# A change to a kernel

A Trainium2 kernel in raw Bass. Each change is traced through the code before it is run; then its result is given, and at the end why.

## The inputs

From the reference program:

~~~python
kernel_name = 'mk_gnn_preln_d2_gnn_r8_d3d61d'
~~~

The reference program's inputs, by name, type and shape:

~~~text
x: float32 [1250, 1024]
src: int32 [20000]
dst: int32 [20000]
edge_weight: float32 [20000]
L0_gnn_wenc: float32 [500, 1024]
L0_gnn_benc: float32 [500]
L0_gnn_wdec: float32 [1024, 500]
L0_gnn_bdec: float32 [1024]
L0_gnn_conv_weight: float32 [500, 500]
L0_gnn_lin_weight: float32 [500, 500]
L1_gnn_W: float32 [1024, 1024]
L1_gnn_b: float32 [1024]
~~~

## The kernel

This version passes the check below. Parts that the changes do not touch are left out, as marked.

~~~python
from contextlib import ExitStack
import concourse.bass as bass
from concourse import mybir
ALU = mybir.AluOpType
ACT = mybir.ActivationFunctionType
AX = mybir.AxisListType.X
F32 = mybir.dt.float32
F32R = mybir.dt.float32r
F16 = mybir.dt.float16
BF16 = mybir.dt.bfloat16
I32 = mybir.dt.int32
N = 1250
E = 20000
DIM = 1024
EMB = 500
PB = 125
NB = 10
FB = 4
KB = 8
NG = 5
GN = 250
# ... lines 22 to 42 left out
R1 = 5984
RA = R1 + 13120
A_SLOT = 10016
RC = RA + NG * A_SLOT
RH = RC + 25024
H_SLOT = 8000
RW = RH + NG * H_SLOT
RZ = RW + 32000
Z_SLOT = 16000
RN = RZ + 2 * Z_SLOT
RX = RN + 4064
# ... lines 54 to 59 stand in the diff
        self.by = by
        self.events = list(events)
        self.values = {e: (i + 1) * by for i, e in enumerate(self.events)}
        self.n = 0
    def at(self, *event):
        return self.sem, self.values[event]
    def up(self, *event):
        assert self.events[self.n] == event, (self.events[self.n], event)
        self.n += 1
        return self.sem, self.by
class Steps:
# ... lines 71 to 73 left out
    def up(self):
        self.n += 1
        return self.sem, 1
    def now(self):
        return self.sem, self.n
def f32(ap):
    return ap.bitcast(F32)
def build(nc, x, src, dst, ew, dst_s, sd_rows, w_rows, wenc, benc, conv, lin, wdec, W, b, out):
# ... lines 82 to 84 left out
    def signal(name, events, by=1):
        return Signal(sem(name), events, by)
    def at(name, offset, shape, dt):
        return nc.alloc_sbuf_tensor_at(name, shape, dt, offset=SBUF0 + offset)
# ... lines 89 to 109 left out
    col = {name: small(name, [128, NB], F32, 4) for name in
# ... lines 111 to 160 left out
    oulo = [at("oulo_0", R1, [128, FB, GN], F32R)] + hlo[:NG - 1]
    ouhi = [at("ouhi_0", R1 + 4000, [128, FB, GN], F32R)] + hhi[:NG - 1]
    wd32 = at("wd32", RA, [128, FB, DIM], F32)
    wdlo = at("wdlo", RA, [128, FB, DIM], F32R)
    wdhi = at("wdhi", RA + 2 * A_SLOT, [128, FB, DIM], F32R)
    x1 = at("x1", RW, [128, NB, DIM], F32)
    ghi = [at(f"ghi_{i}", RG + i * 4096, [128, DIM], F16) for i in range(NB)]
    glo = [at(f"glo_{i}", RG + i * 4096 + 2048, [128, DIM], F16) for i in range(NB)]
# ... lines 169 to 182 stand in the diff
    ge_f = at("ge_f", RX + 15296, [128, 5, CH], F32)
    gz = at("gz", RX + 18496, [128, 512], BF16)
    ge_i = at("ge_i", R1, [128, 2, CH], I32)
    ge_w = at("ge_w", R1 + 1280, [128, CH], F32)
# ... lines 187 to 197 stand in the diff
    SPLIT = 4 * GN // WD // BATCH
    def hot_tile(i):
        return i % NHOT if i < SPLIT else (2, 0)[(i - SPLIT) % 2]
# ... lines 201 to 203 left out
    hots = [[] for _ in SLOTS]
# ... lines 205 to 208 left out
    assert [i for h in hots for i in h] == list(range(NBATCH))
# ... lines 210 to 217 left out
    turns = {}
    for g in range(NG):
        for fo in range(FB):
# ... lines 221 to 231 stand in the diff
        return 5 - h if k in (1, 3) else 6 + h
    def agg_bank(g, fo):
        return (g * FB + fo) % 6
    def dec_bank(k, c):
        return (2 * k + c) % 6
    def one(n):
        return [(i,) for i in range(n)]
    GF = [(g, f) for g in range(NG) for f in range(FB)]
    KC = [(k, c) for k in range(NB) for c in range(2)]
# ... lines 241 to 244 left out
    d_gat = [signal(f"d_gat{i}", [()], 16) for i in range(4)]
    d_cv = signal("d_cv", [()], 16)
    d_lin = signal("d_lin", [()], 16)
# ... lines 248 to 257 stand in the diff
    spread = signal("spread", [()])
    counted = signal("counted", one(2))
    row_ok = signal("row_ok", one(2))
# ... lines 261 to 314 left out
    wdlo_ok = signal("wdlo_ok", one(FB))
    dec_done = signal("dec_done", KC)
    x1_ok = signal("x1_ok", KC)
    ve_ok = signal("ve_ok", one(NB))
    sqk_ok = signal("sqk_ok", one(NB))
    nb2_ok = signal("nb2_ok", one(NB))
    ghi_ok = signal("ghi_ok", one(NB))
# ... lines 322 to 335 stand in the diff
    g_sums = signal("g_sums", [(k, what) for k in range(NB) for what in ("sum", "turn0", "turn1")])
    g_take = signal("g_take", [(k, what) for k in range(NB) for what in ("lo", "turn0", "turn1")])
    g_put = signal("g_put", one(NB), 16)
    g_dq = signal("g_dq", [()])
    clt_in = [signal(f"clt_in{i}", [("v", k) for k in range(i, NB, 2)] + [("u", u) for u in range(NG)], 16)
              for i in range(2)]
    clt_used = signal("clt_used", [("v", k) for k in range(NB)] + [("u", u) for u in range(NG)])
    vs, As, gs = Steps(sem("vector_step")), Steps(sem("scalar_step")), Steps(sem("general_step"))
    def sync(q):
# ... lines 345 to 380 left out
        q.dma_start(dinv_d[0].rearrange("(k p) -> p k", p=PB), col["dinv"][0:PB, :],
# ... lines 382 to 384 left out
        q.wait_ge(*d_dinv.at())
        q.dma_start(dinv_row[0:PB, :], dinv_d.to_broadcast([PB, N])).then_inc(*d_drow.up())
        q.wait_ge(*agg_done.at(1, FB - 1))
# ... lines 388 to 394 stand in the diff
                        ).then_inc(*clt_in[i].up(*event))
        with q.If(general > 0):
            for k in range(NB):
# ... lines 398 to 425 stand in the diff
        p.affine_select(out=identf[:, :], in_=identf[:, :], compare_op=ALU.not_equal, fill=1.0, base=0,
                        pattern=[[-1, 128]], channel_multiplier=1).then_inc(*made_p.up("identf"))
        p.iota(thr[:, :], [[WD * HW, 2]], base=0, channel_multiplier=WD,
               allow_small_or_imprecise_dtypes=True).then_inc(*made_p.up("thr"))
        for g in range(NG - 1):
# ... lines 431 to 456 left out
        p.memset(f32(ouhi[0][:, 0, :]), 1.0).then_inc(*one_row0.up())
        p.wait_ge(*A_put.at(NU - 1))
        p.wait_ge(*made_v.at("loops"))
# ... lines 460 to 481 stand in the diff
        def count_samples(i):
            if i == 0:
                a.wait_ge(*spread.at())
# ... lines 485 to 487 left out
            a.activation(junk[0:HW], ps_all[0:HW, 0:5, 0:500], ACT.Sign, scale=-1.0, bias=thr_half[0:HW, i:i + 1],
# ... lines 489 to 497 left out
        def wenc_hi(f):
            a.wait_ge(*d_we[f].at())
            a.activation(wehi[f][:, :, :], we32[f][:, :, :], ACT.Copy).then_inc(*whi_a.up(f))
# ... lines 501 to 523 left out
        def adj_evac(u):
            bank = 3 + u % 3
# ... lines 526 to 531 left out
        def conv_evac_hi(k):
            a.wait_ge(*conv_done.at(k))
            a.activation(h2hi[0:PB, k, :], ps[(NE + k) % 3][0:PB, 0:EMB], ACT.Copy).then_inc(*h2hi_ok.up(k))
# ... lines 535 to 545 left out
        for s, slot in enumerate(SLOTS):
# ... lines 547 to 588 left out
            if s in (17, 18):
                js = slice(2 * s - 34, 2 * s - 32)
                a.wait_ge(*d_cv.at())
                a.activation(cvhi[:, js, :], cv32[:, js, :], ACT.Copy).then_inc(*cvhi_ok.up(s - 17))
            if s == 19:
                a.wait_ge(*d_lin.at())
                a.activation(lnhi[:, :, :], ln32[:, :, :], ACT.Copy).then_inc(*lnhi_ok.up())
            if slot[0] == "conv":
                conv_evac_hi(slot[1])
        def split_A(g, s0):
# ... lines 599 to 604 left out
            a.activation(Ahi[g % 2][0:PB, s0:s0 + 5, :], A32[g][0:PB, s0:s0 + 5, :], ACT.Copy).then_inc(*ahi_ok.up(g, s0))
        def agg_evac(g, fo):
# ... lines 607 to 609 left out
            a.activation(ouhi[g][0:PB, fo, :], ps[agg_bank(g, fo)][0:PB, 0:GN], ACT.Copy).then_inc(*ouhi_ok.up(g, fo))
# ... lines 611 to 616 left out
        def turn_put(g, fo, n, k, js):
            bank = 6 + n
# ... lines 619 to 626 left out
        for g in range(NG):
            for fo in range(FB):
# ... lines 629 to 634 left out
                if g == NG - 1:
                    if fo == 0:
                        a.wait_ge(*d_wd.at())
                    a.activation(wdhi[:, fo, :], wd32[:, fo, :], ACT.Copy).then_inc(*wdhi_ok.up(fo))
                for n, (k, js) in enumerate(turns.get((g, fo), ())):
                    turn_put(g, fo, n, k, js)
            if g == 0:
                a.wait_ge(*dr_ok.at())
                a.activation(col["sq"][0:PB, :], col["dr"][0:PB, :], ACT.Sqrt).then_inc(*sq_ok.up())
        for half in range(2):
            a.wait_ge(*turned.at("d", half))
# ... lines 646 to 649 left out
            ins.then_inc(*ct_ok.up("d", half))
        def norm2_root(k):
            a.wait_ge(*ve_ok.at(k))
            a.activation(col["sq"][0:PB, k:k + 1], col["ve"][0:PB, k:k + 1], ACT.Sqrt).then_inc(*sqk_ok.up(k))
        def norm2_apply(k):
            kw = dict(scale=col["sc2"][0:PB, k:k + 1], bias=col["nb2"][0:PB, k:k + 1])
            a.wait_ge(*nb2_ok.at(k))
            a.activation(ghi[k][0:PB, :], x1[0:PB, k, :], ACT.Relu, **kw).then_inc(*ghi_ok.up(k))
            for c in range(2):
                if k >= 2:
# ... lines 660 to 688 stand in the diff
        v.memset(col["vx"][:, :], 0.0).then_inc(*vs.up())
        zeros = vs.now()
        v.wait_ge(*made_p.at("thr"))
        v.tensor_scalar(thr_half[:, :], thr[:, :], 0.5, None, ALU.subtract).then_inc(*made_v.up("thr_half"))
# ... lines 693 to 703 left out
        def find_windows(t):
            v.wait_ge(*counted.at(t))
            v.tensor_scalar(cnt[0:HW, t:t + 1], cnt[0:HW, t:t + 1], 0.5, NSAMP / 2 - 1.0, ALU.mult, ALU.add).then_inc(*vs.up())
            v.wait_ge(*vs.now())
            v.tensor_scalar(row_i[0:HW, t:t + 1], cnt[0:HW, t:t + 1], 0.0, None, ALU.max).then_inc(*row_ok.up(t))
        def with_eps(c0, c1, scale=1.0):
            return v.tensor_scalar(col["ve"][0:PB, c0:c1], mv[0:PB, c0:c1, 1], scale, EPS, ALU.mult, ALU.add)
        def norm_step(n):
            c0, c1 = NORMS[n]
            cs = slice(c0, c1)
# ... lines 714 to 719 left out
            elif c0 < 6:
                with_eps(c0, c0 + 1).then_inc(*vs.up())
                with_eps(c0 + 1, c1, 1.0 / DIM).then_inc(*vs.up())
            else:
                with_eps(c0, c1, 1.0 / DIM).then_inc(*vs.up())
            v.wait_ge(*vs.now())
            v.tensor_scalar(y.bitcast(I32), var.bitcast(I32), -0.5, float(0x5F3759DF), ALU.mult, ALU.add).then_inc(*vs.up())
            for new in (y, y, d):
                v.wait_ge(*vs.now())
                v.tensor_tensor(t, y, y, ALU.mult).then_inc(*vs.up())
                v.wait_ge(*vs.now())
                v.scalar_tensor_tensor(t2, t, -0.5, var, ALU.mult, ALU.mult).then_inc(*vs.up())
                v.wait_ge(*vs.now())
                ins = v.scalar_tensor_tensor(new, t2, 1.5, y, ALU.add, ALU.mult)
                ins.then_inc(*(rstd_ok.up(n) if new is d else vs.up()))
            v.wait_ge(*rstd_ok.at(n))
            v.scalar_tensor_tensor(col["nb"][0:PB, cs], mv[0:PB, cs, 0], -1.0, d, ALU.mult, ALU.mult).then_inc(*norm_ok.up(n))
        def z_lo(k):
            g, i = divmod(k, 2)
            for h in range(2):
                o_ap = zlo[g % 2][:, 4 * h:4 * h + 4, i * PB:i * PB + PB]
# ... lines 741 to 744 left out
        def wenc_lo(f):
            v.wait_ge(*(whi_a if f else whi_p).at(f))
            v.tensor_tensor(welo[f][:, :, :], we32[f][:, :, :], f32(wehi[f][:, :, :]), ALU.subtract).then_inc(*wlo_ok.up(f))
# ... lines 748 to 752 left out
        def hot_batch(i):
# ... lines 754 to 769 left out
            v.wait_ge(*vs.now())
# ... lines 771 to 777 left out
        def edge_keys():
            src_i = sdw[0:HW, :, 0, :]
            K = [k[0:HW] for k in kf]
            v.wait_ge(*d_gat[0].at())
            v.wait_ge(*d_gat[2].at())
            v.tensor_scalar(K[1], src_i, 1.0 / PB, -0.496, ALU.mult, ALU.add).then_inc(*vs.up())
# ... lines 784 to 786 left out
            v.tensor_scalar(K[3], K[1], MAGIC, None, ALU.add).then_inc(*vs.up())
# ... lines 788 to 791 left out
            v.tensor_scalar(K[1], K[3], MAGIC, None, ALU.subtract).then_inc(*vs.up())
            v.wait_ge(*vs.now())
            v.scalar_tensor_tensor(kb[0:HW, 0], K[1], -float(PB), K[0], ALU.mult, ALU.add).then_inc(*key_ok.up("s"))
            v.tensor_tensor(K[4], K[1], K[2], ALU.add).then_inc(*vs.up())
            v.wait_ge(*vs.now())
            v.tensor_copy(kb[0:HW, 1], K[4]).then_inc(*key_ok.up("key"))
            v.tensor_scalar(K[3], K[4], 0.0, None, ALU.is_ge).then_inc(*vs.up())
            v.wait_ge(*vs.now())
            v.scalar_tensor_tensor(K[5], K[4], float(KEYS), K[3], ALU.is_lt, ALU.mult).then_inc(*vs.up())
            v.wait_ge(*vs.now())
            v.tensor_reduce(got[0:HW, :], K[5].rearrange("p a e -> p (a e)"), AX, ALU.add).then_inc(*key_ok.up("got"))
        def edge_weights():
            K = [k[0:HW] for k in kf]
# ... lines 805 to 875 left out
        with v.If(general > 0):
# ... lines 877 to 896 left out
            for k in range(NB):
# ... lines 898 to 914 left out
                for bk, c0, c1 in BANKS:
                    v.tensor_copy(C[0:PB, k, c0:c1], ps[bk][0:PB, 0:c1 - c0]).then_inc(*gs.up())
                    v.wait_ge(*gs.now())
# ... lines 918 to 921 left out
                v.tensor_reduce(col["degx"][0:PB, k:k + 1], lo, AX, ALU.add).then_inc(*gs.up())
                for half in range(2):
                    view = ps[6 + half][0:PB, :].bitcast(F16).rearrange("p (j c) -> p j c", c=128)[:, :, 0:PB]
                    v.wait_ge(*g_sums.at(k, f"turn{half}"))
                    if k:
                        v.wait_ge(*g_put.at(k - 1))
                    v.tensor_copy(g_clt[0:PB, 5 * half:5 * half + 5, :], view[:, 0:5, :]).then_inc(*g_take.up(k, f"turn{half}"))
            v.wait_ge(*g_put.at(NB - 1))
            v.wait_ge(*g_take.at(NB - 1, "turn1"))
            v.wait_ge(*gs.now())
# ... lines 932 to 937 left out
        def split_A(g, s0):
            v.wait_ge(*ahi_ok.at(g, s0))
            v.tensor_tensor(Alo[g][0:PB, s0:s0 + 5, :], A32[g][0:PB, s0:s0 + 5, :], f32(Ahi[g % 2][0:PB, s0:s0 + 5, :]),
                            ALU.subtract).then_inc(*alo_ok.up(g, s0))
# ... lines 942 to 947 left out
        for g in range(NG):
            for fo in range(FB):
# ... lines 950 to 952 left out
                if g == 0:
                    for k in range(fo * 4 + 1, min(NB, fo * 4 + 4), 2):
                        v.wait_ge(*diagC.at(k))
                        v.tensor_reduce(col["deg"][0:PB, k:k + 1], C[0:PB, k, :], AX, ALU.add).then_inc(*deg_v.up(k))
                if g == 1:
                    if fo == 0:
                        v.wait_ge(*d_drow.at())
                    for k in range(3 * fo, min(NB, 3 * fo + 3)):
                        if k:
                            v.wait_ge(*va_ok.at(k - 1))
                        v.tensor_tensor_reduce(vjunk[0:PB, :], C[0:PB, k, :], dinv_row[0:PB, :], 1.0, 0.0, ALU.mult, ALU.add,
                                               col["va"][0:PB, k:k + 1]).then_inc(*va_ok.up(k))
                if g == NG - 1:
                    v.wait_ge(*wdhi_ok.at(fo))
                    v.tensor_tensor(wdlo[:, fo, :], wd32[:, fo, :], f32(wdhi[:, fo, :]), ALU.subtract).then_inc(*wdlo_ok.up(fo))
            if g == 0:
# ... lines 969 to 971 left out
                v.tensor_tensor(deg, col["deg"][0:PB, :], col["degx"][0:PB, :], ALU.add).then_inc(*dr_ok.up())
                v.wait_ge(*sq_ok.at())
                v.reciprocal(y, col["sq"][0:PB, :]).then_inc(*vs.up())
                v.wait_ge(*vs.now())
                v.tensor_tensor(t, y, y, ALU.mult).then_inc(*vs.up())
                v.wait_ge(*vs.now())
                v.tensor_tensor(t2, t, deg, ALU.mult).then_inc(*vs.up())
                v.wait_ge(*vs.now())
                v.tensor_scalar(t, t2, -0.5, 1.5, ALU.mult, ALU.add).then_inc(*vs.up())
                v.wait_ge(*vs.now())
                v.tensor_tensor(col["dinv"][0:PB, :], t, y, ALU.mult).then_inc(*dinv_ok.up())
                v.wait_ge(*dinv_ok.at())
                v.tensor_scalar(col["dsc"][0:PB, :], col["dinv"][0:PB, :], 1.0 / GSCALE, None, ALU.mult).then_inc(*vs.up())
        dsc_ready = vs.now()
        with v.If(general > 0):
            v.wait_ge(*ct_ok.at("d", 1))
            v.memset(ps[7][0:PB, 0:32], 0.0).then_inc(*gs.up())
            v.tensor_scalar(col["dr"][0:PB, :], col["dinv"][0:PB, :], GSCALE, None, ALU.mult).then_inc(*gs.up())
            for j in range(3):
                v.wait_ge(*gs.now())
                ins = v.tensor_copy(dq[0:PB, :, j], col["dr"][0:PB, :])
                if j < 2:
                    ins.then_inc(*gs.up())
                    v.wait_ge(*gs.now())
                    v.tensor_tensor(col["dr"][0:PB, :], col["dr"][0:PB, :], dq[0:PB, :, j], ALU.subtract).then_inc(*gs.up())
# ... lines 997 to 999 left out
            v.tensor_reduce(col["dr"][0:PB, :], ps[7][0:PB, 0:30].rearrange("p (k j) -> p k j", j=3), AX, ALU.add
                            ).then_inc(*gs.up())
            v.wait_ge(*gs.now())
            v.tensor_scalar(col["vx"][0:PB, :], col["dr"][0:PB, :], 1.0 / GSCALE, None, ALU.mult).then_inc(*gs.up())
            v.wait_ge(*gs.now())
        v.wait_ge(*va_ok.at(NB - 1))
        v.tensor_tensor(col["vx"][0:PB, :], col["va"][0:PB, :], col["vx"][0:PB, :], ALU.add).then_inc(*vs.up())
        v.wait_ge(*vs.now())
        v.tensor_tensor(col["vb"][0:PB, :], col["vx"][0:PB, :], col["dinv"][0:PB, :], ALU.mult).then_inc(*vs.up())
# ... lines 1009 to 1015 stand in the diff
            v.wait_ge(*x1_ok.at(k, c))
            return v.bn_stats(stats[0:PB, k, c, :], x1[0:PB, k, 512 * c:512 * c + 512])
        def norm2_step(k, n):
            ks = slice(k, k + 1)
            y, t, t2, var, r, s2 = (col[name][0:PB, ks] for name in ("ry", "rt", "rt2", "ve", "rstd", "sc2"))
            if n == 0:
                v.wait_ge(*sqk_ok.at(k))
                v.reciprocal(y, col["sq"][0:PB, ks]).then_inc(*vs.up())
            else:
                v.wait_ge(*step_done[0])
            if n == 1:
                v.tensor_tensor(t, y, y, ALU.mult).then_inc(*vs.up())
            if n == 2:
                v.tensor_tensor(t2, t, var, ALU.mult).then_inc(*vs.up())
            if n == 3:
                v.tensor_scalar(t, t2, -0.5, 1.5, ALU.mult, ALU.add).then_inc(*vs.up())
            if n == 4:
                v.tensor_tensor(r, t, y, ALU.mult).then_inc(*vs.up())
            if n == 5:
                v.tensor_scalar(s2, r, col["dinv"][0:PB, ks], GSCALE, ALU.mult, ALU.mult).then_inc(*vs.up())
# ... lines 1036 to 1040 left out
        for k in range(NB):
# ... lines 1042 to 1057 left out
            v.wait_ge(*vs.now())
            with_eps(k, k + 1).then_inc(*ve_ok.up(k))
        for n in range(7):
            norm2_step(NB - 1, n)
        k = NB - 1
        for c in range(2):
            cs = slice(512 * c, 512 * c + 512)
# ... lines 1065 to 1092 stand in the diff
        def mm_loaded(o_ap, lhsT, rhs, stop):
            return t.add_instruction(mybir.InstMatmult(
                name=nc.get_next_instruction_name(), engine=mybir.EngineType.PE,
                ins=[t.lower_ap(rhs), t.lower_ap(lhsT, for_matmul_weights=True)], outs=[t.lower_ap(o_ap)],
                start_tensor_calc=False, stop_tensor_calc=stop, tile_size=(128, 128), tile_position=(0, 0), ldweights=False))
        def turn_z(k):
# ... lines 1099 to 1101 left out
            for h in range(2):
                if k != 1:
                    t.wait_ge(*relu_a.at(k, h))
                if k > 1:
                    t.wait_ge(*zlo_ok.at({2: 0, 3: 1, 4: 2}.get(k, k - 1), h))
# ... lines 1107 to 1113 left out
        def slot_bank(s):
            if s >= 3:
                b4 = SLOTS[s - 3]
                t.wait_ge(*(hhi_ok.at(*b4[1:]) if b4[0] == "enc" else h2lo_ok.at(b4[1])))
            return ps[s % 3]
        def enc(s, ws):
            g, f = SLOTS[s][1:]
            i = g % 2
            o_ap = slot_bank(s)[0:PB, 0:GN]
# ... lines 1123 to 1144 left out
        def first_hi(f):
            o_ap = slot_bank(f)[0:PB, 0:GN]
# ... lines 1147 to 1155 left out
        def conv_block(s, ws):
# ... lines 1157 to 1159 left out
            o_ap = slot_bank(s)[0:PB, 0:EMB]
            if k == 0:
                t.wait_ge(*cvhi_ok.at(1))
            for j in range(FB):
                L, H = hlo[g][0:PB, j, n0:n0 + PB], hhi[g][0:PB, j, n0:n0 + PB]
# ... lines 1165 to 1178 left out
        def adj_window(w):
# ... lines 1180 to 1187 left out
            S, bank = s_hot[r][:, q, :, g], ps[3 + u % 3]
# ... lines 1189 to 1197 left out
        for _ in range(WARM):
# ... lines 1199 to 1229 left out
        def count_again():
# ... lines 1231 to 1234 left out
            for k in range(NB):
# ... lines 1236 to 1241 left out
                mm(ps[bk][0:PB, c0:c0 + PB], identb[0:PB, 0:PB], identb[0:PB, 0:PB], False, False).then_inc(g_empty, 1)
# ... lines 1243 to 1255 left out
                for half in range(2):
# ... lines 1257 to 1259 left out
                    ins.then_inc(*g_sums.up(k, f"turn{half}"))
        def agg_lin(g, fo):
# ... lines 1262 to 1268 left out
            o_ap, fs = ps[n % 6][0:PB, 0:GN], slice(fo * PB, fo * PB + PB)
            if n == 0:
                t.wait_ge(*lnhi_ok.at())
            for j in range(FB):
                H, L = hhi[g][0:PB, j, :], hlo[g][0:PB, j, :]
# ... lines 1274 to 1278 left out
        def agg_edges(g, fo):
            o_ap, fs = ps[agg_bank(g, fo)][0:PB, 0:GN], slice(fo * PB, fo * PB + PB)
# ... lines 1281 to 1295 left out
        def aggregate():
# ... lines 1297 to 1311 left out
            for half in range(2):
# ... lines 1313 to 1316 left out
                ins.then_inc(*turned.up("d", half))
# ... lines 1318 to 1325 left out
        def decode():
            for k in range(NB):
                for c in range(2):
                    m = 2 * k + c
                    t.wait_ge(*(x1_ok.at(*KC[m - 6]) if m >= 6 else oulo_ok.at(*GF[18 + m if m < 2 else 12 + m])))
                    g, i = divmod(k, 2)
                    ns, cs = slice(i * PB, i * PB + PB), slice(512 * c, 512 * c + 512)
                    o_ap = ps[dec_bank(k, c)][0:PB, 0:512]
                    for j in range(FB):
                        K = PB + 1 if j == 0 else PB
                        H, L = ouhi[g][0:K, j, ns], oulo[g][0:PB, j, ns]
# ... lines 1337 to 1343 left out
                        mm(o_ap, H, wdlo[0:K, j, cs], False, False)
                        ins = mm(o_ap, L, wdhi[0:PB, j, cs], False, j == FB - 1)
                    ins.then_inc(*dec_done.up(k, c))
        def bank_of(item):
            b4, bank = before8[item], bank8[item]
# ... lines 1349 to 1355 stand in the diff
            ks = slice(k * 128, (k + 1) * 128)
            if u == 0:
                t.wait_ge(*ghi_ok.at(d))
            mm(o_ap, ghi[d][0:PB, ks], ct, d == 0, False)
            if u == 0:
                t.wait_ge(*(glo_p.at(d, 1) if d < NB - 1 else glo_v.at(d, 1)))
            return mm(o_ap, glo[d][0:PB, ks], ct, False, d == NB - 1)
# ... lines 1363 to 1373 left out
        def u_group(u, extra):
            if u == 0:
                for ks in (range(0, 6), range(6, 8)):
                    banks = {k: bank_of(("u", u, k)) for k in ks}
                    for d in range(NB - 1):
                        for k in ks:
                            u_mm(k, banks[k], u, d)
                    if extra:
                        u_extra(u, ks, banks)
                    for k in ks:
                        u_mm(k, banks[k], u, NB - 1).then_inc(*u_done.up(u, k))
                return
            for k in range(KB):
                bank = bank_of(("u", u, k))
                for d in range(NB - 1):
                    u_mm(k, bank, u, d)
# ... lines 1390 to 1421 stand in the diff
                degrees_extra()
            decode()
            t.wait_ge(*ct_ok.at("d", 1))
            u_and_w(extra)
        with t.If(general == 0):
            second_half(False)
        for done in (agg_done, turned, dec_done, u_done, w_done):
# ... lines 1429 to 1432 left out
    with nc.Block() as block:
        @block.sync
        def _(eng):
            sync(eng)
        @block.gpsimd
        def _(eng):
            gpsimd(eng)
        @block.scalar
        def _(eng):
            scalar(eng)
        @block.vector
        def _(eng):
            vector(eng)
        @block.tensor
        def _(eng):
# ... lines 1448 to 1450 left out
def _layout(x, src, dst, edge_weight, L0_gnn_wenc, L0_gnn_benc, L0_gnn_wdec, L0_gnn_bdec, L0_gnn_conv_weight,
            L0_gnn_lin_weight, L1_gnn_W, L1_gnn_b):
    import numpy as np
    x, src, dst, ew, wenc, benc, wdec, bdec, conv, lin, W, b = (np.asarray(a) for a in (
# ... lines 1455 to 1466 left out
    laid = {
        "x": pad_rows(x.reshape(NB, PB, DIM), 1),
        "src": src, "dst": dst, "ew": ew,
        "dst_s": dst[::STEP].reshape(5, 500),
        "sd_rows": np.concatenate([windows(src, 0), windows(dst, 8191)], axis=1),
        "w_rows": windows(ew, 0),
        "wenc": wenc.reshape(FB, PB, KB, 128).transpose(0, 3, 2, 1),
        "benc": benc.reshape(FB, PB).T,
# ... lines 1475 to 1481 stand in the diff
def kernel(**inputs):
    import concourse.bacc as _bacc
    from concourse import mybir as _mybir
# ... lines 1485 to 1487 left out
    for name, a in _layout(**inputs).items():
# ... lines 1489 to 1494 left out
~~~

## The check

Each version is built for the chip and then run in the instruction-level simulator with its race detector on. The run must end, and the outputs must be finite and agree with the reference within bounds. A version can fail by a data race, a semaphore race, a deadlock, NaN or inf, wrong values, a read of memory that it has not written, or a refusal by the build. The simulator fills memory that was never written with NaN and refuses most reads of bytes that still belong to an earlier tile.

## Change 1, to the kernel above

~~~diff
--- before.py
+++ after.py
@@ -54,6 +54,13 @@
 RG = RW + NB * 4096
 RB = RG + NB * 4096
 REND = 225152
+QUART = 8192
+UNIT = 2016
+RFREE = R1 + 7 * QUART
+ORDER = (5, 2, 1, 6, 3, 4, 7)
+TERMS = {5: ((0, 0, -1), (0, 1, 1)), 2: ((1, 0, 1), (1, 1, -1)), 1: ((0, 0, 1), (1, 1, 1)), 6: ((1, 1, 1),),
+         3: ((0, 1, 1), (1, 1, 1)), 4: ((0, 0, 1), (1, 0, 1)), 7: ((0, 0, 1),)}
+FINAL = ((3, 0, 1), (3, 1, 1), (4, 1, 0), (7, 0, 0))
 class Signal:
     def __init__(self, sem, events, by=1):
         self.sem = sem
@@ -169,14 +176,23 @@
     bb = at("bb", RB, [128, DIM], F32)
     t32o = [RB + 4096, RB + 6144, R1 + 8192, R1 + 10240]
     t32 = [at(f"t32_{i}", t32o[i], [128, 512], F32) for i in range(4)]
-    wp = [RA + 2 * A_SLOT + 16384 + i * 4096 for i in range(3)] + [RH + 4 * H_SLOT, R1, R1 + 4096]
-    wp += [R1 + 8192 + i * 4096 for i in range(10)]
-    assert R1 + 8192 + 40960 <= RA + 2 * A_SLOT + 16384 and wp[2] + 4096 <= RC and RB + 8192 <= REND
-    W32 = [at(f"W32_{t}", wp[2 * t], [128, DIM], F32) for t in range(KB)]
-    Wlo = [at(f"Wlo_{t}", wp[2 * t], [128, DIM], F32R) for t in range(KB)]
-    Whi = [at(f"Whi_{t}", wp[2 * t + 1], [128, DIM], F32R) for t in range(KB)]
-    Uhi = [at(f"Uhi_{i}", RH + i * 16000, [128, KB, GN], F32R) for i in range(2)]
-    Ulo = [at(f"Ulo_{i}", RH + i * 16000 + 8000, [128, KB, GN], F32R) for i in range(2)]
+    U32 = [at(f"U32_{u}", RH + u * H_SLOT, [128, KB, GN], F32) for u in range(NG)]
+    Ulo = [at(f"Ulo_{u}", RH + u * H_SLOT, [128, KB, GN], F32R) for u in range(NG)]
+    RQ = RFREE + 3 * UNIT
+    raw_at = {"B11": R1, "B22": R1 + QUART, "B12": R1 + 2 * QUART, "B21": R1 + 3 * QUART, "S1": R1 + 4 * QUART,
+              "S6": R1 + 5 * QUART, "S7": R1 + 6 * QUART}
+    B32 = {name: at(f"{name}_32", o, [128, 4, 512], F32) for name, o in raw_at.items()}
+    B_OF = {5: "B22", 2: "B11", 1: "S1", 6: "S6", 3: "B12", 4: "B21", 7: "S7"}
+    Blo = {m: at(f"Blo_{m}", raw_at[B_OF[m]], [128, 4, 512], F32R) for m in ORDER}
+    bhi_at = {5: RW, 2: RW + QUART, 1: RW + 2 * QUART, 6: RW + 3 * QUART, 3: RW + 4 * QUART, 4: RQ, 7: RQ + QUART}
+    Bhi = {m: at(f"Bhi_{m}", bhi_at[m], [128, 4, 512], F32R) for m in ORDER}
+    late = [RFREE + i * UNIT for i in range(3)] + [RQ + 2 * QUART + i * UNIT for i in range(4)]
+    s_at = {5: RB, 2: RB + UNIT, 1: late[4], 6: late[5], 7: late[6]}
+    S32 = {m: at(f"S32_{m}", o, [128, 4, PB], F32) for m, o in s_at.items()}
+    Slo = {m: at(f"Slo_{m}", o, [128, 4, PB], F32R) for m, o in s_at.items()}
+    Shi = [at(f"Shi_{i}", o, [128, 4, PB], F32R) for i, o in enumerate([RB + 2 * UNIT, RB + 3 * UNIT] + late[:4])]
+    x1b = at("x1b", RG, [128, NB, DIM], F32)
+    assert late[6] + UNIT <= RH and RB + 4 * UNIT <= REND
     gi_d = at("gi_d", RX, [128, N], F32)
     go_d = at("go_d", RX + 5024, [128, 4, N], BF16)
     go_s = at("go_s", RX + 15040, [128, 128], BF16)
@@ -187,11 +203,13 @@
     ge_b = at("ge_b", R1 + 1920, [128, CH], BF16)
     g_clo = at("g_clo", R1 + 2560, [128, NB, PB], F16)
     g_clt = at("g_clt", R1 + 5120, [128, NB, PB], F16)
-    clt = [at("clt_0", RH + 4 * H_SLOT + 4096, [128, NB, PB], F16), at("clt_1", RB + 4096, [128, NB, PB], F16)]
+    clt = [at(f"clt_{i}", RFREE + i * 2528, [128, NB, PB], F16) for i in range(2)]
+    assert RFREE + 2 * 2528 <= RC
     ps_all = ctx.enter_context(nc.psum_tensor("ps", [128, 8, 512], F32))
     ps = [ps_all[:, i, :] for i in range(8)]
     rows_d = nc.dram_tensor("rows_scratch", (2, N), F32).ap()
     dinv_d = nc.dram_tensor("dinv_scratch", (1, N), F32).ap()
+    x1_d = nc.dram_tensor("x1_scratch", (NB, PB, DIM), F32).ap()
     clo_d = nc.dram_tensor("clo_scratch", (NB, PB, NB * PB), F16).ap()
     SLOTS = [("enc", g, f) for g in range(NG) for f in range(FB)] + [("conv", k) for k in range(NB)]
     NE = NG * FB
@@ -221,11 +239,7 @@
             if (2, 2) <= (g, fo) <= (4, 1):
                 turns[g, fo] = [chunks.pop(0) for _ in range(2) if chunks]
     assert not chunks
-    SEQ = [("u", 0, k) for k in range(KB)] + [("u", 1, k) for k in range(KB)]
-    for u in range(NG):
-        SEQ += [("w", 2 * u + half, c) for half in range(2) for c in range(2)]
-        if u + 2 < NG:
-            SEQ += [("u", u + 2, k) for k in range(KB)]
+    SEQ = [("u", u, k) for u in range(NG) for k in range(KB)] + [("w", u, m) for u in range(NG) for m in ORDER]
     bank8 = {item: (2 + n) % 8 for n, item in enumerate(SEQ)}
     before8 = {item: SEQ[n - 8] if n >= 8 else None for n, item in enumerate(SEQ)}
     def turn_bank(k, h):
@@ -248,10 +262,11 @@
     d_dinv = signal("d_dinv", [()], 16)
     d_drow = signal("d_drow", [()], 16)
     d_wd = signal("d_wd", [()], 16)
-    d_x1 = [signal(f"d_x1_{k}", [()], 16) for k in range(NB)]
+    d_x1 = [signal(f"d_x1_{k}", [("x",), ("biased",)], 16) for k in range(NB)]
+    d_away = signal("d_away", one(NB), 16)
     d_bb = signal("d_bb", [()], 16)
-    d_W = [signal(f"d_W{t}", [()], 16) for t in range(KB)]
-    d_out = signal("d_out", [(k, c, i) for k, c in KC for i in range(2)], 16)
+    d_B = {name: signal(f"d_{name}", [()], 16) for name in ("B22", "B11", "B12", "B21")}
+    d_out = signal("d_out", [(u, half, c, i) for u in range(NG) for _, half, c in FINAL for i in range(2)], 16)
     made_p = signal("made_p", [("identf0",), ("identf",), ("thr",), ("iota",)])
     made_v = signal("made_v", [("ones",), ("thr_half",), ("identh",), ("identb",), ("loops",)])
     d16_ok = signal("d16_ok", [()])
@@ -322,14 +337,20 @@
     t32_ok = signal("t32_ok", KC)
     glo_p = signal("glo_p", [(k, c) for k in range(NB - 1) for c in range(2)])
     glo_v = signal("glo_v", [(NB - 1, c) for c in range(2)])
-    Whi_ok = signal("Whi_ok", one(KB))
-    Wlo_ok = signal("Wlo_ok", one(KB))
     u_done = signal("u_done", [e[1:] for e in SEQ if e[0] == "u"])
-    uhi_ok = signal("uhi_ok", [e[1:] for e in SEQ if e[0] == "u"])
-    ulo_ok = signal("ulo_ok", [e[1:] for e in SEQ if e[0] == "u"])
-    w_done = signal("w_done", KC)
+    u_put = signal("u_put", [e[1:] for e in SEQ if e[0] == "u"])
     bias_ok = signal("bias_ok", one(NB))
-    out_ok = signal("out_ok", KC)
+    Bsum_ok = signal("Bsum_ok", [(m,) for m in (1, 6, 7, 3, 4)])
+    Bhi_ok = signal("Bhi_ok", [(m,) for m in ORDER])
+    Blo_ok = signal("Blo_ok", [(m,) for m in ORDER])
+    W_SEQ = [e[1:] for e in SEQ if e[0] == "w"]
+    S_ok = signal("S_ok", [(u, m) for u in range(NG) for m in (5, 2, 1, 6, 7)])
+    Shi_ok = signal("Shi_ok", W_SEQ)
+    Slo_ok = signal("Slo_ok", W_SEQ)
+    w_done = signal("w_done", W_SEQ)
+    term_ok = signal("term_ok", [(u, m, n) for u, m in W_SEQ for n in range(len(TERMS[m]))])
+    def last_term(u, m):
+        return term_ok.at(u, m, len(TERMS[m]) - 1)
     g_made = signal("g_made", one(2))
     g_in = signal("g_in", one(3), 16)
     g_full, g_empty = sem("g_full"), sem("g_empty")
@@ -388,7 +409,7 @@
         q.dma_start(wd32[:, :, :], wdec).then_inc(*d_wd.up())
         q.wait_ge(*agg_done.at(NG - 1, FB - 1))
         for k in range(NB):
-            q.dma_start(x1[:, k, :], x[k]).then_inc(*d_x1[k].up())
+            q.dma_start(x1[:, k, :], x[k]).then_inc(*d_x1[k].up("x"))
         q.dma_start(bb[0:PB, :], b.to_broadcast([PB, DIM])).then_inc(*d_bb.up())
         def load_clt(i, *event):
             q.dma_start(clt[i][0:PB].rearrange("p a c -> p (a c)"), clo_d[event[-1] * 2 + i if event[0] == "u" else event[-1]]
@@ -398,28 +419,30 @@
                 if k >= 2:
                     q.wait_ge(*clt_used.at("v", k - 2))
                 load_clt(k % 2, "v", k)
-        def load_W(t):
-            q.dma_start(W32[t][:, :], W[t]).then_inc(*d_W[t].up())
-        load_W(0)
-        load_W(1)
-        q.wait_ge(*dec_done.at(1, 1))
-        load_W(2)
         q.wait_ge(*dec_done.at(NB - 1, 1))
         q.wait_ge(*glo_p.at(NB - 2, 1))
         q.wait_ge(*glo_v.at(NB - 1, 1))
-        for t in range(3, KB):
-            load_W(t)
+        for name, load in d_B.items():
+            q.dma_start(B32[name][:, :, :], W[int(name[1]) - 1, int(name[2]) - 1]).then_inc(*load.up())
+        for k in range(NB):
+            q.wait_ge(*bias_ok.at(k))
+            q.dma_start(x1_d[k], x1[0:PB, k, :]).then_inc(*d_away.up(k))
         with q.If(general > 0):
             for u in range(NG):
                 for i in range(2):
                     q.wait_ge(*(clt_used.at("u", u - 1) if u else clt_used.at("v", NB - 1)))
                     load_clt(i, "u", u)
-        for k, c in KC:
-            q.wait_ge(*out_ok.at(k, c))
-            cs = slice(512 * c, 512 * c + 512)
-            for i, (r0, r1) in enumerate(((0, 120), (120, PB))):
-                q.dma_start(out[k * PB + r0:k * PB + r1, cs], x1[r0:r1, k, cs]).then_inc(*d_out.up(k, c, i))
-        q.wait_ge(*d_out.at(NB - 1, 1, 1))
+        q.wait_ge(*u_done.at(NG - 1, KB - 1))
+        for k in range(NB):
+            q.wait_ge(*d_away.at(k))
+            q.dma_start(x1b[0:PB, k, :], x1_d[k]).then_inc(*d_x1[k].up("biased"))
+        for u in range(NG):
+            for m, half, c in FINAL:
+                k, cs = 2 * u + half, slice(512 * c, 512 * c + 512)
+                q.wait_ge(*term_ok.at(u, m, [t[:2] for t in TERMS[m]].index((half, c))))
+                for i, (r0, r1) in enumerate(((0, 120), (120, PB))):
+                    q.dma_start(out[k * PB + r0:k * PB + r1, cs], x1b[r0:r1, k, cs]).then_inc(*d_out.up(u, half, c, i))
+        q.wait_ge(*d_out.at(NG - 1, 0, 0, 1))
     def gpsimd(p):
         p.memset(identf[:, :], 0.0).then_inc(*made_p.up("identf0"))
         p.wait_ge(*made_p.at("identf0"))
@@ -460,22 +483,46 @@
         for k in range(NB):
             d_ap = C[0:PB, k, k * PB:(k + 1) * PB]
             p.tensor_tensor(d_ap, d_ap, loops[0:PB, 0:PB], ALU.add).then_inc(*diagC.up(k))
-        def split_W(t):
-            p.wait_ge(*Whi_ok.at(t))
-            p.tensor_tensor(Wlo[t][:, :], W32[t][:, :], f32(Whi[t][:, :]), ALU.subtract).then_inc(*Wlo_ok.up(t))
         for k in range(NB - 1):
             for c in range(2):
                 p.wait_ge(*t32_ok.at(k, c))
                 cs = slice(512 * c, 512 * c + 512)
                 p.tensor_tensor(glo[k][0:PB, cs], t32[(2 * k + c) % 4][0:PB, :], ghi[k][0:PB, cs], ALU.subtract
                                 ).then_inc(*glo_p.up(k, c))
-            if k == 1:
-                split_W(0)
-                split_W(1)
-            if k == 3:
-                split_W(2)
-        for t in range(3, KB):
-            split_W(t)
+        def quarter(u, i, j):
+            return U32[u][:, 4 * j:4 * j + 4, i * PB:i * PB + PB]
+        def row_sum(u, m):
+            one_of, other, op = {5: ((0, 0), (0, 1), ALU.add), 2: ((1, 0), (1, 1), ALU.add), 1: ((0, 0), (1, 1), ALU.add),
+                                 6: ((1, 0), (0, 0), ALU.subtract), 7: ((0, 1), (1, 1), ALU.subtract)}[m]
+            if u:
+                p.wait_ge(*w_done.at(u - 1, m))
+            p.tensor_tensor(S32[m][:, :, :], quarter(u, *one_of), quarter(u, *other), op).then_inc(*S_ok.up(u, m))
+        def row_lo(u, m):
+            i = {3: 0, 4: 1}.get(m)
+            of = S32[m][:, :, :] if i is None else quarter(u, i, i)
+            o_ap = Slo[m][:, :, :] if i is None else Ulo[u][:, 4 * i:4 * i + 4, i * PB:i * PB + PB]
+            p.wait_ge(*Shi_ok.at(u, m))
+            p.tensor_tensor(o_ap, of, f32(Shi[W_SEQ.index((u, m)) % 6][:, :, :]), ALU.subtract).then_inc(*Slo_ok.up(u, m))
+        p.wait_ge(*Blo_ok.at(3))
+        p.wait_ge(*bias_ok.at(NB - 1))
+        for u in range(NG):
+            p.wait_ge(*u_put.at(u, KB - 1))
+            row_sum(u, 5)
+            row_sum(u, 2)
+            row_lo(u, 5)
+            if u == 0:
+                row_lo(u, 2)
+                p.wait_ge(*u_done.at(NG - 1, KB - 1))
+                row_sum(u, 1)
+                row_sum(u, 6)
+            else:
+                row_sum(u, 1)
+                row_lo(u, 2)
+                row_sum(u, 6)
+            row_lo(u, 1)
+            row_sum(u, 7)
+            for m in (6, 3, 4, 7):
+                row_lo(u, m)
     def scalar(a):
         a.wait_ge(*made_v.at("ones"))
         a.activation(col["sq"][:, 0:1], onesf[:, 0:1], ACT.Sigmoid)
@@ -660,29 +707,53 @@
                     a.wait_ge(*glo_p.at(k - 2, c))
                 a.activation(t32[(2 * k + c) % 4][0:PB, :], x1[0:PB, k, 512 * c:512 * c + 512], ACT.Relu, **kw
                              ).then_inc(*t32_ok.up(k, c))
-        def split_W(t):
-            a.wait_ge(*d_W[t].at())
-            a.activation(Whi[t][:, :], W32[t][:, :], ACT.Copy).then_inc(*Whi_ok.up(t))
         for k in range(NB):
             norm2_root(k)
             if k > 0:
                 norm2_apply(k - 1)
-            if k == 2:
-                split_W(0)
-                split_W(1)
-            if k == 4:
-                split_W(2)
         norm2_apply(NB - 1)
-        for item in SEQ:
-            if item[0] == "u":
-                u, k = item[1:]
+        def u_evac(u):
+            for k in range(KB):
                 a.wait_ge(*u_done.at(u, k))
-                if u >= 2 and k == 0:
-                    a.wait_ge(*w_done.at(2 * u - 3, 1))
-                a.activation(Uhi[u % 2][:, k, :], ps[bank8[item]][:, 0:GN], ACT.Copy).then_inc(*uhi_ok.up(u, k))
-                if (u, k) == (0, KB - 1):
-                    for t in range(3, KB):
-                        split_W(t)
+                a.activation(U32[u][:, k, :], ps[bank8["u", u, k]][:, 0:GN], ACT.Copy).then_inc(*u_put.up(u, k))
+        def W_hi(m):
+            if m in (2, 5):
+                a.wait_ge(*d_B[B_OF[m]].at())
+            else:
+                a.wait_ge(*Bsum_ok.at(m))
+            if ORDER.index(m) < 5:
+                a.wait_ge(*d_away.at(2 * ORDER.index(m) + 1))
+            a.activation(Bhi[m][:, :, :], B32[B_OF[m]][:, :, :], ACT.Copy).then_inc(*Bhi_ok.up(m))
+        def row_hi(u, m):
+            n = W_SEQ.index((u, m))
+            if n >= 6:
+                a.wait_ge(*w_done.at(*W_SEQ[n - 6]))
+            if m in (3, 4):
+                i = m - 3
+                a.wait_ge(*u_put.at(u, KB - 1))
+                of = U32[u][:, 4 * i:4 * i + 4, i * PB:i * PB + PB]
+            else:
+                a.wait_ge(*S_ok.at(u, m))
+                of = S32[m][:, :, :]
+            a.activation(Shi[n % 6][:, :, :], of, ACT.Copy).then_inc(*Shi_ok.up(u, m))
+        for u in range(NG):
+            u_evac(u)
+            if u == 1:
+                for m in (5, 2, 1):
+                    W_hi(m)
+            if u == 2:
+                W_hi(6)
+                W_hi(3)
+            if u == 3:
+                row_hi(0, 5)
+                row_hi(0, 2)
+        row_hi(0, 1)
+        W_hi(4)
+        row_hi(0, 6)
+        W_hi(7)
+        for n, (u, m) in enumerate(W_SEQ):
+            if n >= 4:
+                row_hi(u, m)
     def vector(v):
         v.memset(onesf[:, :], 1.0).then_inc(*made_v.up("ones"))
         v.memset(col["degx"][:, :], 0.0)
@@ -1009,7 +1080,7 @@
         vb_ready = vs.now()
         def residual(k, c):
             r = x1[0:PB, k, 512 * c:512 * c + 512]
-            v.wait_ge(*d_x1[k].at())
+            v.wait_ge(*d_x1[k].at("x"))
             v.wait_ge(*dec_done.at(k, c))
             v.tensor_tensor(r, r, ps[dec_bank(k, c)][0:PB, 0:512], ALU.add).then_inc(*x1_ok.up(k, c))
         def norm2_stats(k, c):
@@ -1065,28 +1136,49 @@
             v.wait_ge(*t32_ok.at(k, c))
             v.tensor_tensor(glo[k][0:PB, cs], t32[(2 * k + c) % 4][0:PB, :], ghi[k][0:PB, cs], ALU.subtract
                             ).then_inc(*glo_v.up(k, c))
-        for item in SEQ:
-            bank = bank8[item]
-            if item[0] == "u":
-                u, k = item[1:]
-                v.wait_ge(*uhi_ok.at(u, k))
-                v.tensor_tensor(Ulo[u % 2][:, k, :], ps[bank][:, 0:GN], f32(Uhi[u % 2][:, k, :]), ALU.subtract
-                                ).then_inc(*ulo_ok.up(u, k))
-            if item[0] == "w":
-                k, c = item[1:]
-                r = x1[0:PB, k, 512 * c:512 * c + 512]
-                if c == 0:
-                    if k == 0:
-                        v.wait_ge(*d_bb.at())
-                        v.wait_ge(*vb_ready)
-                        v.wait_ge(*dsc_ready)
-                    v.wait_ge(*(glo_p.at(k, 1) if k < NB - 1 else glo_v.at(k, 1)))
-                    v.scalar_tensor_tensor(x1[0:PB, k, :], bb[0:PB, :], col["vb"][0:PB, k:k + 1], x1[0:PB, k, :], ALU.mult,
-                                           ALU.add).then_inc(*bias_ok.up(k))
-                    v.wait_ge(*bias_ok.at(k))
-                v.wait_ge(*w_done.at(k, c))
-                v.scalar_tensor_tensor(r, ps[bank][0:PB, 0:512], col["dsc"][0:PB, k:k + 1], r, ALU.mult, ALU.add
-                                       ).then_inc(*out_ok.up(k, c))
+        v.wait_ge(*d_bb.at())
+        v.wait_ge(*vb_ready)
+        v.wait_ge(*dsc_ready)
+        for k in range(NB):
+            v.wait_ge(*(glo_p.at(k, 1) if k < NB - 1 else glo_v.at(k, 1)))
+            v.scalar_tensor_tensor(x1[0:PB, k, :], bb[0:PB, :], col["vb"][0:PB, k:k + 1], x1[0:PB, k, :], ALU.mult, ALU.add
+                                   ).then_inc(*bias_ok.up(k))
+        v.tensor_scalar(col["dr"][0:PB, :], col["dsc"][0:PB, :], -1.0, None, ALU.mult).then_inc(*vs.up())
+        minus_ready = vs.now()
+        def W_sum(m, o, one_of, other, op):
+            v.tensor_tensor(B32[o][:, :, :], B32[one_of][:, :, :], B32[other][:, :, :], op).then_inc(*Bsum_ok.up(m))
+        def W_lo(m):
+            v.wait_ge(*Bhi_ok.at(m))
+            v.tensor_tensor(Blo[m][:, :, :], B32[B_OF[m]][:, :, :], f32(Bhi[m][:, :, :]), ALU.subtract
+                            ).then_inc(*Blo_ok.up(m))
+        v.wait_ge(*d_B["B22"].at())
+        v.wait_ge(*d_B["B11"].at())
+        W_sum(1, "S1", "B11", "B22", ALU.add)
+        v.wait_ge(*d_B["B12"].at())
+        W_sum(6, "S6", "B11", "B12", ALU.add)
+        v.wait_ge(*d_B["B21"].at())
+        W_sum(7, "S7", "B21", "B22", ALU.add)
+        W_sum(3, "B12", "B12", "B22", ALU.subtract)
+        W_sum(4, "B21", "B21", "B11", ALU.subtract)
+        for m in (5, 2, 1, 6, 3):
+            W_lo(m)
+        last_of = {}
+        v.wait_ge(*minus_ready)
+        for u, m in W_SEQ:
+            v.wait_ge(*w_done.at(u, m))
+            for n, (half, c, sign) in enumerate(TERMS[m]):
+                k = 2 * u + half
+                r = x1b[0:PB, k, 512 * c:512 * c + 512]
+                scale = col["dsc" if sign > 0 else "dr"][0:PB, k:k + 1]
+                if (k, c) in last_of:
+                    v.wait_ge(*last_of[k, c])
+                else:
+                    v.wait_ge(*d_x1[k].at("biased"))
+                v.scalar_tensor_tensor(r, ps[bank8["w", u, m]][0:PB, 0:512], scale, r, ALU.mult, ALU.add
+                                       ).then_inc(*term_ok.up(u, m, n))
+                last_of[k, c] = term_ok.at(u, m, n)
+            if u == 0 and m in (5, 2):
+                W_lo({5: 4, 2: 7}[m])
     def tensor(t):
         def mm(o_ap, lhsT, rhs, start, stop):
             return t.matmul(o_ap, lhsT, rhs, start=start, stop=stop)
@@ -1349,7 +1441,7 @@
             if b4 is None:
                 t.wait_ge(*(ct_ok.at("d", bank - 6) if bank >= 6 else x1_ok.at(*KC[18 + bank if bank < 2 else 12 + bank])))
             else:
-                t.wait_ge(*(ulo_ok if b4[0] == "u" else out_ok).at(*b4[1:]))
+                t.wait_ge(*(u_put.at(*b4[1:]) if b4[0] == "u" else last_term(*b4[1:])))
             return ps[bank]
         def u_mm(k, bank, u, d):
             o_ap, ct = bank[:, 0:GN], C[0:PB, d, u * GN:(u + 1) * GN]
@@ -1390,32 +1482,29 @@
                 if extra:
                     u_extra(u, [k], {k: bank})
                 u_mm(k, bank, u, NB - 1).then_inc(*u_done.up(u, k))
-        def w_group(u):
-            i = u % 2
-            for half in range(2):
-                hs_ = slice(half * PB, (half + 1) * PB)
-                for c in range(2):
-                    cs = slice(512 * c, 512 * c + 512)
-                    o_ap = bank_of(("w", 2 * u + half, c))[0:PB, 0:512]
-                    for k in range(KB):
-                        H, L = Uhi[i][:, k, hs_], Ulo[i][:, k, hs_]
-                        if half == 0 and c == 0:
-                            t.wait_ge(*ulo_ok.at(u, k))
-                        if u == 0 and half == 0 and c == 0:
-                            t.wait_ge(*Whi_ok.at(k))
-                        mm(o_ap, H, Whi[k][:, cs], k == 0, False)
-                        if u == 0 and half == 0 and c == 0:
-                            t.wait_ge(*Wlo_ok.at(k))
-                        mm(o_ap, H, Wlo[k][:, cs], False, False)
-                        ins = mm(o_ap, L, Whi[k][:, cs], False, k == KB - 1)
-                    ins.then_inc(*w_done.up(2 * u + half, c))
+        def w_product(u, m):
+            o_ap = bank_of(("w", u, m))[0:PB, 0:512]
+            H = Shi[W_SEQ.index((u, m)) % 6]
+            i = {3: 0, 4: 1}.get(m)
+            L = Slo[m] if i is None else Ulo[u][:, 4 * i:4 * i + 4, i * PB:i * PB + PB]
+            t.wait_ge(*Shi_ok.at(u, m))
+            if u == 0:
+                t.wait_ge(*Bhi_ok.at(m))
+            for j in range(4):
+                mm(o_ap, H[:, j, :], Bhi[m][:, j, :], j == 0, False)
+            if u == 0:
+                t.wait_ge(*Blo_ok.at(m))
+            for j in range(4):
+                mm(o_ap, H[:, j, :], Blo[m][:, j, :], False, False)
+            t.wait_ge(*Slo_ok.at(u, m))
+            for j in range(4):
+                ins = mm(o_ap, L[:, j, :], Bhi[m][:, j, :], False, j == 3)
+            ins.then_inc(*w_done.up(u, m))
         def u_and_w(extra):
-            u_group(0, extra)
-            u_group(1, extra)
             for u in range(NG):
-                w_group(u)
-                if u + 2 < NG:
-                    u_group(u + 2, extra)
+                u_group(u, extra)
+            for u, m in W_SEQ:
+                w_product(u, m)
         def second_half(extra):
             aggregate()
             if extra:
@@ -1475,7 +1564,7 @@
         "conv": pad_rows(conv.reshape(FB, PB, EMB).transpose(1, 0, 2), 0),
         "lin": pad_rows(lin.T.reshape(FB, PB, EMB).transpose(1, 0, 2), 0),
         "wdec": wd,
-        "W": W.T.reshape(KB, 128, DIM),
+        "W": W.T.reshape(2, 4, 128, 2, 512).transpose(0, 3, 2, 1, 4),
         "b": b.reshape(1, DIM),
     }
     return {name: np.ascontiguousarray(laid[name]) for name in _INS}
~~~

### Trace

1. Hunks in order.
- Constants: QUART 8192, UNIT 2016, RFREE, ORDER, TERMS and FINAL are added.
- Buffers: W32/Wlo/Whi and Uhi go. U32/Ulo (RH), B32/Blo (R1), Bhi (RW and RQ), S32/Slo, Shi and x1b (RG) come. `clt` moves to RFREE, and DRAM scratch x1_d is added.
- SEQ: 40 u items, then 35 w items, over eight PSUM banks.
- Signals: `d_x1[k]` gets two events. `d_away`, `d_B`, `Bsum_ok`, `Bhi_ok`, `Blo_ok`, `S_ok`, `Shi_ok`, `Slo_ok`, `u_put` and `term_ok` come. Whi_ok, Wlo_ok, uhi_ok, ulo_ok and out_ok go.
- Sync: four B loads, ten stores x1 to x1_d, ten loads back to x1b, and output stores in FINAL order.
- Pool: row_sum and row_lo. Scalar: u_evac, W_hi, row_hi. Vector: biases, W_sum, W_lo, terms. Tensor: w_product. Layout: W becomes [2,2,128,4,512].

2. Is the seven-product algebra right? Products 5, 2, 1, 6, 3, 4, 7 are (A11+A12)B22, (A21+A22)B11, (A11+A22)(B11+B22), (A21-A11)(B11+B12), A11(B12-B22), A22(B21-B11), (A12-A22)(B21+B22). TERMS gives C11 = -M5+M1+M4+M7, C12 = M5+M3, C21 = M2+M4, C22 = -M2+M1+M6+M3. All are right. The layout puts W.T row 512a+128b+p at [a, c, p, b], and U32 chunk 4a+b matches it. FINAL picks the last term of each block: 3 for C12 and C22, 4 for C21, 7 for C11.

3. Do the increments follow the event lists? Scalar makes Bhi 5, 2, 1, 6, 3, 4, 7. Vector makes Blo 5, 2, 1, 6, 3, then 4 and 7 after w (0,5) and (0,2). `W_sum` goes 1, 6, 7, 3, 4, as Bsum_ok lists. Pool gives S 5, 2, 1, 6, 7 in both branches and Slo in ORDER. No assertion fires.

4. Space, relative to R1: RA is 13120, and RC is 13120+50080 = 63200. RFREE is 57344, and late[2] runs 61376 to 63376, which enters C by 176 bytes. RQ is 63392, late[6] ends at 63392+16384+8064 = 87840, and RH is 88224. The assert holds. late[2] is Shi[4], first written by row_hi(0,3), after `u_evac(4)` waited on all u_done. Bhi[4] and Bhi[7] are also written after that. Pool writes late[4] only past `p.wait_ge(*u_done.at(NG - 1, KB - 1))`. C is dead in each case.

5. Is RB free for S32[5]? It lies over bb. Pool waits `bias_ok.at(NB - 1)`, and vector waited for every glo before that, so the t32 tiles are read too. Shi[0] and Shi[1] follow S_ok. The B loads cover the old wdlo, wdhi and t32; sync waits dec_done(9,1), glo_p and glo_v first. The clt slots end at 62400, below RC, and lie above wdhi's end at 49536.

6. In-place tiles. Blo[5] overwrites B22 after W_sum 1, 7 and 3 on the same Vector queue, and after scalar's Bhi_ok. W_sum(3) writes B12 in place, after W_sum(6) read it, on the same Vector queue. Ulo quarters (0,0) and (1,1) are written after row_sum(u,7) in Pool order.

7. Can the queues lock? Scalar's row_hi(0,5) needs S_ok(0,5), which needs Blo_ok(3), which needs Bhi_ok(3), issued after u_evac(2). Those need d_away, fed by bias_ok, and vector reaches the biases without any u or w result. At n=6, row_hi(0,7) waits w_done(0,5), whose operands are ready. At n=7, row_hi(1,5) needs row_sum(1,5), which Pool reaches after row_lo(0,7). The last, n=34, waits w_done of item 28, (4,5). Nothing closes a cycle.

8. PSUM: u item n≥8 waits u_put of n-8, and w item 40 reuses bank 2 after u_put of item 32. Item 48 waits last_term of item 40. No bank has two users.

9. Now the new DMA semaphore: `d_away = signal("d_away", one(NB), 16)`, one semaphore for ten stores. Sync runs
`q.wait_ge(*bias_ok.at(k))` then `q.dma_start(x1_d[k], x1[0:PB, k, :]).then_inc(*d_away.up(k))`.
Is store k complete before store k+1 is issued? Only bias_ok is awaited. A bias step is about 1024 fp32 elements, roughly 1.2 us, and a DMA has about 2 us fixed cost. Stores 0, 1 and 2 can be in flight together.

10. Who waits on partial values? Scalar: `a.wait_ge(*d_away.at(2 * ORDER.index(m) + 1))`, which is 32 for m=5, 64 for m=2, 96 for m=1, 128, then 160. Sync: `q.wait_ge(*d_away.at(k))` with 16, 32 and so on up to 160. "DMA: Bandwidth & Descriptors" in the Trainium skill states that completion is not FIFO per issuing engine, and that two DMAs in flight on one semaphore let a later one's increments fill an earlier count. 125 partitions do not even use sixteen engines: the sequencer posts some of the increments at once for each store. So value 32 can be met by part of stores 0 and 1 plus the first increments of store 2.

11. Does another wait cover it? W_hi(5) also waits `d_B["B22"]`, a load issued earlier than the stores, which says nothing about them. u_done carries no DMA completion. After the wait Bhi[5] overwrites RW to RW+8192, which holds x1 rows 0 and 1, still being read by the stores. The wait at 160 is sound, being the total, but 32 to 128 are not. The neighbours differ: d_x1 and d_B have a semaphore per transfer, and d_out is awaited only at its total.

12. d_x1[k] with two events: "x" was awaited by vector before the bias and the store, so "biased" cannot mix with it. That one closes.

13. Weighing: algebra, space, order and banks hold. The remaining fault is the shared d_away count, whose intermediate waits can be met by different stores' increments, with an overwrite of x1 as its consequence. The semaphore race should be met first, at scalar's wait for 32 before Bhi[5]. The doubt is whether the detector treats stores of one queue as ordered.

Verdict before the run: it fails with a semaphore race (chance of passing: 27 in 100).

### Result

The version failed with a semaphore race.

~~~text
SemaphoreRace: Activation (I-1325) waits for semaphore $131 d_away >= 32, which can be met by SP (I-365) (incremented it to 16), SP (I-367) (incremented it to 32) and also by SP (I-381) (incremented it to 144), SP (I-383) (incremented it to 160): on hardware the wait may pass after either.
~~~

## Trying a fix

Step 10 found it: Activation's `d_away >= 32` can be met by SP's later stores, `I-381` and `I-383`, besides `I-365` and `I-367`. One repair is to have counts awaited only at their total; one semaphore per two stores matches scalar's pairs and spends four more semaphores, not nine.

~~~diff
--- before.py
+++ after.py
@@ -264,5 +264,5 @@
     d_wd = signal("d_wd", [()], 16)
     d_x1 = [signal(f"d_x1_{k}", [("x",), ("biased",)], 16) for k in range(NB)]
-    d_away = signal("d_away", one(NB), 16)
+    d_away = [signal(f"d_away{i}", one(2), 16) for i in range(NB // 2)]
     d_bb = signal("d_bb", [()], 16)
     d_B = {name: signal(f"d_{name}", [()], 16) for name in ("B22", "B11", "B12", "B21")}
@@ -427,5 +427,5 @@
         for k in range(NB):
             q.wait_ge(*bias_ok.at(k))
-            q.dma_start(x1_d[k], x1[0:PB, k, :]).then_inc(*d_away.up(k))
+            q.dma_start(x1_d[k], x1[0:PB, k, :]).then_inc(*d_away[k // 2].up(k % 2))
         with q.If(general > 0):
             for u in range(NG):
@@ -435,5 +435,5 @@
         q.wait_ge(*u_done.at(NG - 1, KB - 1))
         for k in range(NB):
-            q.wait_ge(*d_away.at(k))
+            q.wait_ge(*d_away[k // 2].at(1))
             q.dma_start(x1b[0:PB, k, :], x1_d[k]).then_inc(*d_x1[k].up("biased"))
         for u in range(NG):
@@ -723,5 +723,5 @@
                 a.wait_ge(*Bsum_ok.at(m))
             if ORDER.index(m) < 5:
-                a.wait_ge(*d_away.at(2 * ORDER.index(m) + 1))
+                a.wait_ge(*d_away[ORDER.index(m)].at(1))
             a.activation(Bhi[m][:, :, :], B32[B_OF[m]][:, :, :], ACT.Copy).then_inc(*Bhi_ok.up(m))
         def row_hi(u, m):
~~~

Each semaphore now counts exactly two stores and both consumers wait for 32, its total, so no other store can stand in. Every Bhi tile written over x1 follows the stores of its two rows, and every load back follows its own store. The new cost is four semaphores against the 256 on the core, of which some are reserved, with part of the allocation unprinted. The other risk is a later fault in the tile reuse that this race hid; the printed waits appear to cover it. Chance of passing: 79 in 100.

The patched version passed the check.

The run confirms that the race is gone and that no second fault stood behind it in this check; the patched version was not run on a chip. The patch cures the fault, because each `d_away` semaphore is awaited only when both its stores are counted. The load back of an even block now also names its odd neighbour's store, but this adds no delay: the last `u_done`, which sync awaits first, already follows scalar's five `d_away` waits. Waiting only at totals is one repair, not the only one: issuing a later store only after the earlier stores have landed would also meet the rule.

## Why change 1 failed

The rule, for DMA increments: unless earlier waits already show that the transfers had landed, a wait for a count is safe only if increments that it did not count are ordered after it, or after those that it counted. "DMA: Bandwidth & Descriptors" in the Trainium skill supports this for DMAs: with two in flight on one semaphore a later one's increments can fill an earlier count, so it advises one semaphore per in-flight slot. Before the change no store of `x1` was awaited at a partial count: the output stores were awaited only at their total, and each W load had its own semaphore.

A chip could be harmed. The slowest dimension is 125, so by the page k is 5, and sync's sequencer posts the other 11 of each increment at once. Three stores in flight could give 33 with no data landed. `Bhi[5]`, at RW to RW+8192, could then overwrite x1 blocks 0 and 1 before they reach `x1_d`. That corruption was not run. Sync's waits for 16 to 144 are also below the total, but the loads back were not exposed. They come after `q.wait_ge(*u_done.at(NG - 1, KB - 1))`; that product waits `u_put` of (3, 7), which scalar issues after `W_hi(3)` has waited for 160, so every store had landed.

The trace in hindsight. The verdict before the run was right. Steps 9 to 11 decided it, and the message names the wait that step 13 expected first. Step 5 is false where it says that the B loads cover `wdhi`: they end 32768 bytes past R1 and `wdhi` starts at 33152. It is the sums `S1`, `S6` and `S7` that cover it, each written after the loads that it reads, so the same waits hold. Step 11's "u_done carries no DMA completion" holds, as to these stores, for the products before `W_hi(5)`, but not for group 4, which follows scalar's wait for 160. Step 11 has another false phrase: "d_x1 and d_B have a semaphore per transfer". This holds for `d_B`, but `d_x1[k]` carries two transfers, "x" and "biased", as step 12 itself says; they are never in flight together. The doubt in step 13 is settled: the detector does not take the increments of these stores, all of one queue, as ordered. The patched version passed with the algebra, space, order and banks of the change untouched, so no further fault in them showed in this check.

To carry over. When a change puts several DMA transfers on one semaphore, look at each wait below the total and ask whether a later transfer could already be in flight. If so, and if it was not issued only after the earlier ones had landed, the count does not show which transfer has landed, even with a single issuing queue.
